# A change to a kernel

A Trainium2 kernel in raw Bass. Each change is traced through the code before it is run; then its result is given, and at the end why.

## The inputs

From the reference program:

~~~python
kernel_name = 'mk_adaln_ffn_d1_seqx_r4_30d875'
~~~

The reference program's inputs, by name, type and shape:

~~~text
x: float32 [2, 1024, 256]
cond_1024: float32 [2, 256]
L0_cond_weight: float32 [256, 256]
L0_ffn_router_w: float32 [8, 256]
L0_ffn_router_b: float32 [8]
L0_ffn_lang_w: float32 [4, 256]
L0_ffn_lang_b: float32 [4]
L0_ffn_w1: float32 [8, 256, 1024]
L0_ffn_b1: float32 [8, 1024]
L0_ffn_w2: float32 [8, 1024, 256]
L0_ffn_b2: float32 [8, 256]
~~~

## The kernel

This version passes the check below. Parts that the changes do not touch are left out, as marked.

~~~python
from contextlib import ExitStack
import concourse.bass as bass
from concourse import mybir
F32, F16 = mybir.dt.float32, mybir.dt.float16
F8 = mybir.dt.float8e4
BF16 = mybir.dt.bfloat16
I16, I32, U32 = mybir.dt.int16, mybir.dt.int32, mybir.dt.uint32
ALU, ACT, AX = mybir.AluOpType, mybir.ActivationFunctionType, mybir.AxisListType
ON_PE, ON_DVE = mybir.EngineType.PE, mybir.EngineType.DVE
RED = bass.bass_isa.ReduceOp
P = 128
NB, SEQ, D = 2, 1024, 256
E, L, F = 8, 4, 1024
NR = E + L
N = NB * SEQ
T = N // P
TB = T // NB
K = 2
NT = N * K // P + E - 1
WIDE = range(E, NT)
KD, KF = D // P, F // P
GH = KF // 2
ROW = D + E
ROW16 = 2 * ROW
EPS = 1e-8
HALF = KD * F
SLOTS = 4
# ... lines 28 to 34 stand in the diff
SPLIT_ORDER = (0, 2, 4, 6, 9, 8, 3, 7, 11, 1, 10, 12, 13, 14, 15, 5)
# ... lines 36 to 51 stand in the diff
FIELD_SCALE = 268 - 64
FIELD_GELU = 27
FIELD_MAX = 254
ULP = float(1 << 23)
ROUND = 1.5 * ULP
FIELD_H = 389 - 127
FIELD_HB = 267
FIELD_O = 113 + 64
C_GELU, C_H, C_O, C_P, NCUR = KF, KF + 1, KF + 2, KF + 3, KF + 4
def adaln_moe(nc, x, cond, cw, rw, rb, lw, lb, w1, b1, w2, b2, out):
    y_rows = nc.dram_tensor("y_rows", (N + P, ROW), F32, kind="Internal").ap()
    x_tiles = x.rearrange("b (p t) d -> p b t d", p=P)
    y_tiles = y_rows[0:N, :].rearrange("(b p t) r -> p b t r", b=NB, p=P)
# ... lines 65 to 67 left out
    with ctx:
        def sb(name, shape, dt=F32):
            return ctx.enter_context(nc.sbuf_tensor(name, shape, dt))
        def sem(name):
            return ctx.enter_context(nc.semaphore(name))
        wsp = sb("wsp", [P, E, 4 * HALF], F16)
# ... lines 74 to 83 left out
        def carve(n):
            at[0] += n
            assert at[0] <= 2 * HALF
            return scratch[:, at[0] - n:at[0]]
# ... lines 88 to 94 stand in the diff
        y_halves = payh[:, :, 0:2 * D].rearrange("p t (s n) -> p t s n", s=2)
        ident = sb("ident", [P, P])
        ident16 = sb("ident16", [P, P], F16)
        tri = sb("tri", [P, P], F16)
        ones = sb("ones", [P, P], F16)
        ones32 = sb("ones32", [P, P])
# ... lines 101 to 106 left out
        before = sb("before", [P, E, E])
# ... lines 108 to 115 left out
        RL = rows[0:NR, 1, 0:D]
        biasr = sb("biasr", [P, NR])
        R = sb("R", [P, KD, NR])
# ... lines 119 to 131 left out
        ymax = sb("ymax", [P, 2])
        yt = sb("yt", [P, 1], I32)
        yscale = sb("yscale", [P, 1])
        bmx = sb("bmx", [P, E])
        bm8 = sb("bm8", [E, 1])
# ... lines 137 to 139 left out
        yg = sb("yg", [P, 2])
        s1 = sb("s1", [P, 5, T])
        pe1 = sb("pe1", [P, 3, T])
        M16 = sb("M16", [P, T, E], F16)
        Mt = sb("Mt", [P, E], F16)
        tl = sb("tl", [P, 2, E])
# ... lines 146 to 151 left out
        warm = sb("warm", [P, 1])
# ... lines 153 to 163 left out
        lg, lpp, le = share(T, NR), share(T, L + 1), share(T, L)
# ... lines 165 to 167 left out
        pex = payv[:, :, D:ROW]
# ... lines 169 to 174 left out
        ohv = onehot[:, :].rearrange("p (s c) -> p s c", s=P)
        xwords = onehot[:, 0:RING * 2 * D].bitcast(F32).rearrange("p (r n) -> p r n", r=RING)
        xsp = onehot[:, 0:RING * 2 * D].rearrange("p (r s k n) -> p r s k n", r=RING, s=2, k=KD)
# ... lines 178 to 184 stand in the diff
        cond_in = sem("cond_in"); cw_in = sem("cw_in"); rl_in = sem("rl_in"); b1_in = sem("b1_in"); bias_in = sem("bias_in")
        x_in = [sem(f"x_in{c}") for c in range(len(XCHUNKS) - 1)]
        w_in = [sem(f"w_in{i}") for i in range(max(PLACE) + 1)]
        b2_in = sem("b2_in"); pads_out = sem("pads_out"); x_copied = sem("x_copied"); y_written = sem("y_written")
        p_written = sem("p_written")
        cond_psum = sem("cond_psum"); wt_psum = sem("wt_psum"); wt_ready = sem("wt_ready"); rl_psum = sem("rl_psum")
        sq_ready = sem("sq_ready"); v_psum = sem("v_psum"); v_ready = sem("v_ready"); v_root = sem("v_root")
        d_ready = sem("d_ready"); rd_ready = sem("rd_ready"); d_psum = sem("d_psum"); wr_psum = sem("wr_psum")
# ... lines 193 to 199 stand in the diff
        te_ready = sem("te_ready")
        w_sq = sem("w_sq"); w_max = sem("w_max"); w_raw = sem("w_raw"); w_rounded = sem("w_rounded")
        gram_done, w_psum, w_scaled, w_t = (
            [sem(f"{name}{g}") for g in range(len(GROUPS))] for name in ("gram_done", "w_psum", "w_scaled", "w_t"))
        w_high = sem("w_high"); w_split = sem("w_split")
        tab_ready = sem("tab_ready"); field_h = sem("field_h"); field_o = sem("field_o")
        dve_step = sem("dve_step"); cur_ready = sem("cur_ready")
        gathered = [sem(f"gathered{r}") for r in range(ROWS)]
        t_done = sem("t_done"); turned = [sem(f"turned{r}") for r in range(RING)]; x_split = sem("x_split")
        l1_done = sem("l1_done"); gelu_done = sem("gelu_done"); h_high0 = sem("h_high0"); h_high1 = sem("h_high1")
        h_split = sem("h_split"); l2_done = sem("l2_done"); o_sum = sem("o_sum"); o_read = sem("o_read"); o_ready = sem("o_ready"); o_last = sem("o_last")
        added = sem("added")
# ... lines 212 to 237 left out
            return len([i for i in range(TURNED, j + 1) if i % RING == j % RING])
        def wait_turned(eng, j):
            if j < TURNED:
# ... lines 241 to 246 stand in the diff
                skip_runtime_bounds_check_because="te counts experts and is cut off at the last one")
            return values
        def lookup(engine):
            known = {}
            def expert(j):
                if j < E:
                    return j
                if j not in known:
                    n = min(BATCH, NT - j)
                    known.update(zip(range(j, j + n), experts_of(engine, j, n)))
                return known[j]
# ... lines 258 to 260 left out
        def _(sp):
            sp.dma_start(W, cw.rearrange("(k p) d -> p k d", p=P)).then_inc(cw_in, 16)
            for c in range(len(XCHUNKS) - 1):
                t0, t1 = XCHUNKS[c], XCHUNKS[c + 1]
                sp.dma_start(xin[:, t0:t1, :], x_tiles[:, t0 // TB, t0 % TB:t0 % TB + t1 - t0, :]).then_inc(x_in[c], 16)
            sp.dma_start(b1r[:, :], b1.rearrange("e (c p) -> (e c) p", p=P)).then_inc(b1_in, 16)
            sp.dma_start(biasr[:, 0:E], rb.rearrange("(a n) -> a n", a=1).broadcast_to([P, E])).then_inc(bias_in, 16)
            sp.dma_start(biasr[:, E:NR], lb.rearrange("(a n) -> a n", a=1).broadcast_to([P, L])).then_inc(bias_in, 16)
            def load_weights(n):
                for m in earlier(n):
                    wait_split(sp, m)
                src = (w1_v if n % 2 == 0 else w2_v)[n // 2]
                dst = staged(n).rearrange("p (k a) d -> p k (a d)", k=KD if n % 2 == 0 else KF)
                sp.dma_start(dst, src).then_inc(w_in[PLACE[n]], 16)
            for n in (0, 4, 2, 11, 8, 6):
                load_weights(n)
            sp.wait_ge(zero_ready, 1)
# ... lines 278 to 284 stand in the diff
                    sp.wait_ge(xt_psum, T // 2)
                    sp.wait_ge(x_max, len(XCHUNKS) - 1)
# ... lines 287 to 292 stand in the diff
            sp.dma_start(b2bc[:, :, :].rearrange("p e d -> p (e d)"),
                         b2.rearrange("(a e) d -> a (e d)", a=1).broadcast_to([P, E * D])).then_inc(b2_in, 16)
            for j in range(RING):
                sp.wait_ge(gathered[j], 16)
# ... lines 297 to 299 left out
            for b in range(NB):
                sp.dma_start(out[b * SEQ:(b + 1) * SEQ, :], x[b]).then_inc(x_copied, 16)
# ... lines 302 to 304 left out
            for j in range(TURNED, NT):
                sp.wait_ge(gathered[j % ROWS], 16 * (j // ROWS + 1))
                sp.wait_ge(l1_done, 2 * (j - RING) + 2)
# ... lines 308 to 311 left out
        def _(pool):
# ... lines 313 to 324 left out
            g.memset(before[:, :, :], float(P)).then_inc(consts, 1)
            g.iota(tok1[:, :], pattern=[[0, K], [SEQ, NB], [1, TB]], base=1, channel_multiplier=TB).then_inc(consts, 1)
# ... lines 327 to 336 left out
            g.tensor_copy(ident16[:, :], ident[:, :]).then_inc(consts2, 1)
            g.tensor_copy(padf[:, :], padi[:, :]).then_inc(consts2, 1)
            g.tensor_copy(tok16[:, :], tok1[:, :]).then_inc(consts2, 1)
            g.tensor_copy(homes[:, :], eids[:, :]).then_inc(consts2, 1)
# ... lines 341 to 348 stand in the diff
                                ALU.add).then_inc(w_rounded, 1)
                pool.wait_ge(w_rounded, g_ + 1)
                g.tensor_scalar(of_group(wscale, g_).bitcast(I32), of_group(wround, g_), -ULP,
                                (FIELD_SCALE + 1 + ROUND) * ULP, ALU.mult, ALU.add).then_inc(w_scaled[g_], 1)
                for n in GROUPS[g_]:
# ... lines 354 to 371 stand in the diff
                                     ).then_inc(gathered[j % ROWS], 16)
            pool.wait_ge(y_written, 16 * 4)
            pool.wait_ge(p_written, 16 * NB)
            pool.wait_ge(pads_out, 32)
            pool.wait_ge(idx_ready, 1)
            def gather_next(j):
                wait_turned(pool, j - ROWS)
                pool.wait_ge(cur_ready, j - ROWS + 1)
# ... lines 380 to 385 stand in the diff
                if j + ROWS + AHEAD < NT:
                    gather_next(j + ROWS + AHEAD)
# ... lines 388 to 394 left out
                if j == 0:
                    pool.wait_ge(x_copied, 16 * NB)
                else:
                    pool.wait_ge(added, 16 * j)
                g.indirect_dma_start(out=out, out_offset=bass.IndirectOffsetOnAxis(ap=idx[:, j:j + 1], axis=0),
                                     in_=outb[:, j % OUTS, :], in_offset=None,
                                     compute_op=ALU.add).then_inc(added, 16)
            pool.wait_ge(added, 16 * NT)
        @block.tensor
        def _(pe):
            mm, tr = nc.tensor.matmul, nc.tensor.transpose
            def keep_warm(n, bank, width):
                for _ in range(n):
                    mm(ps[:, bank, 512 - width:512], ones[:, :], ones[:, 0:1].broadcast_to([P, width]), start=True, stop=True)
# ... lines 409 to 415 left out
            for o in range(KD):
                for k in range(KD):
                    last = tr(ps[:, 0, (o * KD + k) * P:(o * KD + k + 1) * P], W[:, k, o * P:(o + 1) * P], ident[:, :])
            last.then_inc(wt_psum, 1)
            pe.wait_ge(sq_ready, 1)
            for o in range(KD):
                for k in range(KD):
                    last = mm(ps[:, RB, o * NB:(o + 1) * NB], Wsq[:, k, o * P:(o + 1) * P], ysq[:, k, :],
# ... lines 424 to 426 left out
            for k in range(KD):
                last = tr(ps[:, 1, k * NR:(k + 1) * NR], RL[:, k * P:(k + 1) * P], ident[0:NR, 0:NR])
            last.then_inc(rl_psum, 1)
            def transpose_x(q):
                if 2 * q in XCHUNKS:
                    pe.wait_ge(x_in[XCHUNKS.index(2 * q)], 16)
                if q >= 2:
                    pe.wait_ge(xt_ready, q - 1)
                for t in range(2):
                    for k in range(KD):
                        last = tr(ps[:, 6 + q % 2, (t * KD + k) * P:(t * KD + k + 1) * P],
                                  xin[:, 2 * q + t, k * P:(k + 1) * P], ident[:, :])
                last.then_inc(xt_psum, 1)
# ... lines 440 to 442 left out
            for b in range(NB):
                for o in range(KD):
                    last = mm(ps[:, 3, b * D + o * P:b * D + (o + 1) * P],
                              dcol[:, o, b:b + 1].broadcast_to([P, P]), ident[:, :], start=True, stop=True)
            last.then_inc(d_psum, 1)
# ... lines 448 to 450 left out
            for k in range(KD):
                for o in range(KD):
                    last = mm(ps[:, LB, k * NB * NR:(k + 1) * NB * NR], WT[:, o, k * P:(k + 1) * P],
# ... lines 454 to 465 stand in the diff
                for h in range(g):
                    if GRAM_BANKS[h] == GRAM_BANKS[g]:
                        if h < EARLY_GROUPS:
                            pe.wait_ge(w_raw, h + 1)
                        else:
                            pe.wait_ge(w_scaled[h], 1)
                if GRAM_BANKS[g] == SB:
                    pe.wait_ge(nfb_ready, 1)
                for i, n in enumerate(GROUPS[g]):
                    pe.wait_ge(w_in[PLACE[n]], 16 * (len(earlier(n)) + 1))
                    half = staged_flat(n).bitcast(BF16).rearrange("p (a two) -> p a two", two=2)
                    for c in range(HALF // P):
                        cols = half[:, c * P:(c + 1) * P, 1]
                        last = mm(ps[:, GRAM_BANKS[g], i * P:(i + 1) * P], cols, cols, start=(c == 0),
                                  stop=(c == HALF // P - 1))
                last.then_inc(gram_done[g], 1)
            def sum_squares(g):
                if g < EARLY_GROUPS:
                    pe.wait_ge(w_sq, sum(len(h) for h in GROUPS[0:g + 1]))
                else:
                    pe.wait_ge(w_max, g - EARLY_GROUPS + 1)
                mm(ps[:, GRAM_BANKS[g], WS:WS + len(GROUPS[g])], ones32[:, :], of_group(wsum, g), start=True,
                   stop=True).then_inc(w_psum[g], 1)
            pe.wait_ge(consts, 11)
# ... lines 490 to 523 stand in the diff
                if h:
                    mm(place.rearrange("p (t e) -> p t e", e=E), ones[:, :],
                       homes[:, :].rearrange("p (a e) -> p a e", a=1).broadcast_to([P, T, E]), start=False, stop=False)
                for t in range(T - 1):
# ... lines 528 to 545 stand in the diff
                if j:
                    pe.wait_ge(x_split, j)
                row = rows[:, j % ROWS, 0:D].bitcast(F16)
                to = ps[:, XB, 0:D].bitcast(F16)
                for q in range(2 * KD):
                    last = tr(to[:, q * P:(q + 1) * P], row[:, q * P:(q + 1) * P], ident16[:, :])
                last.then_inc(t_done, 1)
            def up_step(j, g, c):
                e = expert(j)
                steps = [(0, 0, 0), (0, 0, 1), (0, 1, 0), (0, 1, 1), (1, 0, 0), (1, 1, 0)]
                for q, (w, k, part) in enumerate(steps):
                    o = w * HALF + k * F + (g * GH + c) * P
                    last = mm(ps[:, HB + (2 * j + g) % RING, c * P:(c + 1) * P],
# ... lines 559 to 561 left out
            def down_step(j, g, c):
# ... lines 563 to 572 left out
                for q, (part, w, width) in enumerate(steps):
                    last = mm(ps[:, OB + j % 2, 0:width], hsp[:, (2 * j + g) % NH, part, c, :],
# ... lines 575 to 577 left out
            def blocks(up, down):
# ... lines 579 to 605 left out
                        down_last = down_step(*down, c)
                if up is not None:
# ... lines 608 to 620 stand in the diff
                if NT - 4 < j < NT - 1:
                    blocks(None, (j - 1, 1))
# ... lines 623 to 636 left out
        def _(act):
# ... lines 638 to 640 left out
            act.dma_start(RL[E:NR, :], lw).then_inc(rl_in, 16)
            act.wait_ge(warm_ready, 1)
            a.activation(warm[:, :], warm[:, :], ACT.Sqrt)
            act.wait_ge(wt_psum, 1)
            a.activation(WT.rearrange("p o i -> p (o i)"), ps[:, 0, :], ACT.Copy).then_inc(wt_ready, 1)
            act.wait_ge(v_ready, 1)
            a.activation(dv[:, 1, :], dv[:, 0, :], ACT.Sqrt).then_inc(v_root, 1)
            def copy_xt(q):
# ... lines 649 to 659 stand in the diff
                    k = column(n)
                    if k >= 2:
                        act.wait_ge(w_sq, k - 1)
                    a.activation(gjunk[:, k % 2, :], ps[:, GRAM_BANKS[g], i * P:(i + 1) * P], ACT.Relu,
                                 accum_out=wsum[:, k:k + 1], saturate=False).then_inc(w_sq, 1)
            def copy_sums(g):
                act.wait_ge(w_psum[g], 1)
                a.activation(of_group(wraw, g), ps[:, GRAM_BANKS[g], WS:WS + len(GROUPS[g])], ACT.Copy).then_inc(w_raw, 1)
            def split_high(n):
                if n in (8, 9):
                    act.wait_ge(idx_ready, 1)
                    act.wait_ge(te_ready, 1)
                    act.wait_ge(p_ready, 1)
                if n in (10, 11):
                    wait_split(act, 6)
                    wait_split(act, 8)
                if n in (12, 13):
                    wait_split(act, 3)
                    wait_split(act, 7)
                    act.wait_ge(l2_done, 2)
                if n in (14, 15):
                    wait_split(act, 1)
                    wait_split(act, 9)
                    wait_split(act, 13)
                    act.wait_ge(l2_done, 1)
                act.wait_ge(w_in[PLACE[n]], 16 * (len(earlier(n)) + 1))
# ... lines 686 to 714 stand in the diff
            def high_h(j):
                act.wait_ge(gelu_done, 2 * j + 1)
                a.activation(hsp[:, 2 * j % NH, 0, :, :].rearrange("p c n -> p (c n)"), h32[:, 0, :], ACT.Copy,
                             scale=cur[:, j % CURS, C_H:C_H + 1]).then_inc(h_high0, 1)
            def gelus(j, g):
# ... lines 720 to 724 left out
                for c in range(GH):
                    cc = g * GH + c
                    to = hraw[:, (2 * j + g) % NH, c, :] if j < DIRECT else h32[:, g, c * P:(c + 1) * P]
                    last = a.activation(to, ps[:, HB + (2 * j + g) % RING, c * P:(c + 1) * P], ACT.Gelu,
                                        bias=cur[:, j % CURS, cc:cc + 1], scale=cur[:, j % CURS, C_GELU:C_GELU + 1])
                last.then_inc(gelu_done, 1)
                if j >= DIRECT and g == 0:
                    high_h(j)
            def weigh(j):
                r = j % OUTS
# ... lines 735 to 750 stand in the diff
                    split_high(n)
            weigh(NT - 2)
            weigh(NT - 1)
        @block.vector
        def _(dve):
            v = nc.vector
            steps = [0]
            def step(ins):
                steps[0] += 1
                ins.then_inc(dve_step, 1)
                dve.wait_ge(dve_step, steps[0])
# ... lines 762 to 783 left out
            for b in range(NB):
                last = v.tensor_tensor(Rd[:, :, b, :], R[:, :, :], dcol[:, :, b:b + 1].broadcast_to([P, KD, NR]), ALU.mult)
# ... lines 786 to 800 left out
            for b in range(NB):
                last = v.tensor_tensor(Wyr[:, b, :, D:], wr[:, b, :, :], ys[:, :, b:b + 1].broadcast_to([P, KD, NR]), ALU.mult)
            last.then_inc(wyr_ready, 1)
            for c in range(2, len(XCHUNKS) - 1):
                max_of_x(c)
            dve.wait_ge(b1_psum, 1)
            step(v.tensor_copy(tab[:, :, 0:KF], ps[:, SB, BM:BM + E * KF].rearrange("p (e c) -> p e c", e=E)))
# ... lines 808 to 824 stand in the diff
                v.tensor_reduce(of_group(wsum, g), ps[:, GRAM_BANKS[g], 0:m * P].rearrange("p (h c) -> p h c", h=m),
                                AX.X, ALU.max).then_inc(w_max, 1)
            def scale_weights(g):
                dve.wait_ge(w_psum[g], 1)
                step(v.tensor_scalar(of_group(wround, g), ps[:, GRAM_BANKS[g], WS:WS + len(GROUPS[g])].bitcast(I32), 2.0 ** -24,
                                     ROUND, ALU.mult, ALU.add))
                v.tensor_scalar(of_group(wscale, g).bitcast(I32), of_group(wround, g), -ULP,
                                (FIELD_SCALE + 1 + ROUND) * ULP, ALU.mult, ALU.add).then_inc(w_scaled[g], 1)
                for n in GROUPS[g]:
                    c = column(n)
                    last = v.tensor_scalar(wt[:, n:n + 1], wround[:, c:c + 1], -(ROUND + 1), 1.0, ALU.add, ALU.mult)
                last.then_inc(w_t[g], 1)
            def split_low(n):
                hi, lo = parts_of(n)
                dve.wait_ge(w_high, SPLIT_ORDER.index(n) + 1)
                v.scalar_tensor_tensor(out=lo, in0=staged(n), scalar=wscale[:, column(n):column(n) + 1], in1=hi,
                                       op0=ALU.mult, op1=ALU.subtract).then_inc(w_split, 1)
            def scale_of_b1(t):
                if t == 0:
                    dve.wait_ge(bm_psum, 1)
                    v.tensor_reduce(bm8[:, :], ps[0:E, SB, 256:256 + P], AX.X, ALU.max).then_inc(b1_max, 1)
                if t == 8:
                    dve.wait_ge(bs_psum, 1)
                    step(v.tensor_scalar(bfield[:, :], ps[:, SB, BS:BS + E].bitcast(I32), 23, None,
# ... lines 849 to 871 stand in the diff
            step(v.tensor_tensor(lpp[:, :, 0:L], le[:, :, :], over(s1[:, 2, :], L), ALU.mult))
            step(v.tensor_tensor(le[:, :, :], lpp[:, :, 0:L], lpp[:, :, 1:L + 1], ALU.add))
            for q in range(E // L):
# ... lines 875 to 880 stand in the diff
                step(v.tensor_tensor(eq[:, :, :], logits, over(s1[:, m, :], E), ALU.is_equal))
                step(v.tensor_tensor(eq[:, :, :], eq[:, :, :], each(first[:, :]), ALU.mult))
# ... lines 883 to 898 stand in the diff
            step(v.tensor_reduce(base[:, 0, :], tmask[:, :, :], AX.X, ALU.add))
            step(v.tensor_tensor(base[:, 1, :], base[:, 0, :], over_base[:, :], ALU.add))
            dve.wait_ge(ranked, 1)
            step(v.scalar_tensor_tensor(out=eq[:, :, :], in0=ps[:, RB, 0:T * E].rearrange("p (t e) -> p t e", e=E),
                                        scalar=float(P), in1=each(base[:, 1, :]), op0=ALU.is_ge, op1=ALU.mult))
            step(v.tensor_tensor(eq[:, :, :], ps[:, RB, T * E:2 * T * E].rearrange("p (t e) -> p t e", e=E), eq[:, :, :],
                                 ALU.add))
            step(v.tensor_tensor(own[:, :, :, :], oh[:, :, :, :], eq[:, :, :].rearrange(
                "p (a t) e -> p a t e", a=1).broadcast_to([P, K, T, E]), ALU.mult))
            with nc.allow_low_precision(reason="slots are whole numbers below 2^13"):
# ... lines 909 to 914 stand in the diff
            v.tensor_tensor(tilehot[:, :, :], iota[:, 0:NT, :], every(1, NT), ALU.is_equal).then_inc(tile_hot, 1)
# ... lines 916 to 925 stand in the diff
            step(v.tensor_scalar(padv[:, :], ps[:, MB, 0:NT], 0.0, padf[:, 0:1], ALU.is_equal, ALU.mult))
            v.scalar_tensor_tensor(out=idx[:, :], in0=ps[:, MB, 0:NT], scalar=-1.0, in1=padv[:, :],
                                   op0=ALU.add, op1=ALU.add).then_inc(idx_ready, 1)
            step(v.tensor_tensor(cmp[:, :, :], tiles_i[:, :, :],
                                 ends[0:1, 1:2, :].broadcast_to([1, NT - E, E]), ALU.is_ge))
            step(v.tensor_reduce(tef[:, :], cmp[:, :, :], AX.X, ALU.add))
            v.tensor_scalar(te[:, E:NT], tef[:, :], float(E - 1), None, ALU.min).then_inc(te_ready, 1)
# ... lines 933 to 952 left out
            expert = lookup(ON_DVE)
# ... lines 954 to 972 left out
            def low_h(j, g):
                hi, lo = parts_of_h(j, g)
                dve.wait_ge(h_high1 if g else h_high0, j - DIRECT + 1)
                v.scalar_tensor_tensor(out=lo, in0=h32[:, g, :], scalar=cur[:, j % CURS, C_H:C_H + 1], in1=hi,
                                       op0=ALU.mult, op1=ALU.subtract).then_inc(h_split, 1)
            def rows_out(j):
# ... lines 979 to 984 left out
                if j < DIRECT:
                    v.tensor_tensor(outb[:, r, :], ps[:, OB + j % 2, 0:D], b2bc[:, e, :], ALU.add).then_inc(o_read, 1)
                    return
                v.scalar_tensor_tensor(out=outb[:, r, :], in0=ps[:, OB + j % 2, 0:D], scalar=cur[:, j % CURS, C_O:C_O + 1],
                                       in1=b2bc[:, bass.ds(e, 1), :].rearrange("p a d -> p (a d)"),
                                       op0=ALU.mult, op1=ALU.add).then_inc(o_sum if j in WIDE else o_read, 1)
                if j in WIDE:
                    dve.wait_ge(o_sum, WIDE.index(j) + 1)
# ... lines 993 to 1002 stand in the diff
                if j > NT - 4:
                    rows_out(j - 1)
# ... lines 1005 to 1055 left out
~~~

## The check

Each version is built for the chip and then run in the instruction-level simulator with its race detector on. The run must end, and the outputs must be finite and agree with the reference within bounds. A version can fail by a data race, a semaphore race, a deadlock, NaN or inf, wrong values, a read of memory that it has not written, or a refusal by the build. The simulator fills memory that was never written with NaN and refuses most reads of bytes that still belong to an earlier tile.

## Change 1, to the kernel above

~~~diff
--- before.py
+++ after.py
@@ -28,7 +28,6 @@
 RING = 3
 OUTS = 5
 ROWS = 5
-WARM = 10
 AHEAD = 2
 DIRECT = 3
 PLACE = (0, 4, 3, 8, 2, 3, 7, 9, 6, 5, 2, 1, 0, 5, 1, 2)
@@ -36,16 +35,16 @@
 HIGHS = {0: (0, 2, 4, 6, 9), 1: (8, 3), 2: (7,), 3: (11,), 5: (1, 10), 7: (12,), 9: (13,), 11: (14,), 13: (15,), 15: (5,)}
 LOWS = {1: (4,), 2: (6, 9, 8, 3), 3: (7,), 4: (11,), 5: (1, 10), 7: (12,), 9: (13,), 11: (14,), 13: (15,), 15: (5,)}
 GROUPS = ((0, 2, 4), (6, 8, 11), (1, 9), (3, 7), (10, 12), (5, 13), (14, 15))
-GRAM_BANKS = (7, 5, 6, 7, 5, 7, 5)
+GRAM_BANKS = (7, 5, 3, 7, 5, 7, 5)
 EARLY_GROUPS = 3
 GRAMS = {4: 4, 7: 5, 9: 6}
 XACT = 5
 TURNED = 7
 CURS = 5
-BANKS_Y = 5
-WIDTH_Y = D + NR
+Y_BANKS = (0, 1, 3)
+ROWS_AT = {"in": (0, 1), "best": (2, 3), "second": (4, 5), "picked": (6, 7), "slots": (8, 9), "tiles": (10, 11), "half": (12, 13), "hot": (14, 15)}
 XCHUNKS = (0, 2, 4, 8, 12, 16)
-BATCH = 31
+BATCH = 8
 NH = 2 * RING
 BIG = 1e30
 MAGIC = 1.5 * float(1 << 23)
@@ -88,7 +87,7 @@
         W = carve(KD * D).rearrange("p (k d) -> p k d", k=KD)
         WT = carve(KD * D).rearrange("p (o i) -> p o i", o=KD)
         Wsq = carve(KD * D).rearrange("p (k d) -> p k d", k=KD)
-        Wyr = carve(NB * KD * WIDTH_Y).rearrange("p (b k n) -> p b k n", b=NB, k=KD)
+        Wyr = carve(NB * KD * (D + NR)).rearrange("p (b k n) -> p b k n", b=NB, k=KD)
         payv = pay[:, :].rearrange("p (t r) -> p t r", t=T)
         payh = pay[:, :].bitcast(F16).rearrange("p (t r) -> p t r", t=T)
         xT = payv[:, :, 0:D]
@@ -178,7 +177,7 @@
         outb = onehot[:, RING * 2 * D:(RING + OUTS) * 2 * D].bitcast(F32).rearrange("p (r n) -> p r n", r=OUTS)
         ps = ctx.enter_context(nc.psum_tensor("ps", [P, 8, 512], F32))
         HB, OB, XB, MB, SB, LB, RB = 0, 3, 6, 4, 5, 4, 2
-        YMAX, YS, BM, BS, WS = 0, 128, 192, 384, 400
+        YMAX, YS, BM, BS, WS, CT = 0, 128, 192, 384, 400, 448
         ones_ready = sem("ones_ready"); ident_set = sem("ident_set"); ident_ready = sem("ident_ready")
         warm_ready = sem("warm_ready"); zero_ready = sem("zero_ready")
         consts = sem("consts"); iota_ready = sem("iota_ready"); consts2 = sem("consts2")
@@ -193,7 +192,8 @@
         wyr_ready = sem("wyr_ready"); b1_psum = sem("b1_psum"); b1_ready = sem("b1_ready"); b1_max = sem("b1_max"); bm_psum = sem("bm_psum"); bs_psum = sem("bs_psum"); nfb_ready = sem("nfb_ready")
         xt_psum = sem("xt_psum"); xt_ready = sem("xt_ready"); x_max = sem("x_max"); x_bound = sem("x_bound"); ym_ready = sem("ym_ready")
         ym_psum = sem("ym_psum"); y_max = sem("y_max"); ys_psum = sem("ys_psum"); ys_ready = sem("ys_ready")
-        y_psum = sem("y_psum"); y_high = sem("y_high"); y_split = sem("y_split"); lg_read = sem("lg_read")
+        y_psum = sem("y_psum"); y_high = sem("y_high"); y_low = sem("y_low")
+        lg_psum = sem("lg_psum"); lg_ready = sem("lg_ready")
         lang_in = sem("lang_in"); lang_exp = sem("lang_exp"); best = sem("best"); second = sem("second"); p_in = sem("p_in")
         p_exp = sem("p_exp"); p_sum = sem("p_sum"); p_inv = sem("p_inv"); picked = sem("picked"); p_ready = sem("p_ready"); counted = sem("counted"); ranked = sem("ranked")
         tile_hot = sem("tile_hot"); tok_hot = sem("tok_hot"); hot_ready = sem("hot_ready"); mapped = sem("mapped"); idx_ready = sem("idx_ready")
@@ -241,6 +241,9 @@
                 eng.wait_ge(t_done, j + 1)
             else:
                 eng.wait_ge(turned[j % RING], 16 * times_turned(j))
+        def low_of_y(engine, t):
+            return engine.scalar_tensor_tensor(out=y_halves[:, t, 1, :], in0=ps[:, Y_BANKS[t % 3], 0:D], scalar=yscale[:, 0:1],
+                                               in1=y_halves[:, t, 0, :], op0=ALU.mult, op1=ALU.subtract)
         def experts_of(engine, j, n):
             _, values = nc.values_load_multi_w_load_instructions(
                 te[0:1, bass.ds(j, n)], engines=(engine,), min_val=0, max_val=E - 1,
@@ -278,7 +281,7 @@
             sp.dma_start(y_rows[N:N + P, :], rows[:, 0, :]).then_inc(pads_out, 16)
             sp.dma_start(out[N:N + P, :], rows[:, 0, 0:D]).then_inc(pads_out, 16)
             for c in range(4):
-                sp.wait_ge(y_split, 4 * c + 4)
+                sp.wait_ge(y_low, 4 * c + 4)
                 sp.dma_start(y_tiles[:, c // 2, c % 2 * 4:c % 2 * 4 + 4, 0:D],
                              payv[:, 4 * c:4 * c + 4, 0:D]).then_inc(y_written, 16)
                 if c == 0:
@@ -287,6 +290,9 @@
                     load_weights(1)
                 if c == 1:
                     load_weights(9)
+                    sp.wait_ge(p_ready, 1)
+                    for b in range(NB):
+                        sp.dma_start(y_tiles[:, b, :, D:ROW], payv[:, b * TB:(b + 1) * TB, D:ROW]).then_inc(p_written, 16)
             load_weights(3)
             load_weights(7)
             sp.wait_ge(p_written, 16 * NB)
@@ -341,8 +347,6 @@
             g.iota(iota[:, :, :], pattern=[[1, P], [0, K * T]], base=0, channel_multiplier=0).then_inc(iota_ready, 1)
             def over(ap, n):
                 return ap.rearrange("p (t a) -> p t a", a=1).broadcast_to([P, T, n])
-            pool.wait_ge(best, 1)
-            g.tensor_tensor(pex, lg[:, :, 0:E], over(s1[:, 3, :], E), ALU.subtract).then_inc(p_in, 1)
             def scale_early(g_):
                 pool.wait_ge(w_raw, g_ + 1)
                 g.tensor_scalar(of_group(wround, g_), of_group(wraw, g_).bitcast(I32), 2.0 ** -24, ROUND, ALU.mult,
@@ -354,18 +358,15 @@
                     c = column(n)
                     last = g.tensor_scalar(wt[:, n:n + 1], wround[:, c:c + 1], -(ROUND + 1), 1.0, ALU.add, ALU.mult)
                 last.then_inc(w_t[g_], 1)
-            scale_early(0)
+            pool.wait_ge(best, 1)
+            g.tensor_tensor(pex, lg[:, :, 0:E], over(s1[:, 3, :], E), ALU.subtract).then_inc(p_in, 1)
             pool.wait_ge(second, 1)
             g.tensor_tensor(pe1[:, 0, :], s1[:, 4, :], s1[:, 3, :], ALU.subtract).then_inc(p_in, 1)
             pool.wait_ge(p_exp, 2)
             g.tensor_scalar(pe1[:, 2, :], pe1[:, 1, :], 1.0, None, ALU.add).then_inc(p_sum, 1)
             pool.wait_ge(p_inv, 1)
             g.tensor_tensor(pex, pex, over(pe1[:, 1, :], E), ALU.mult).then_inc(p_ready, 1)
-            pool.wait_ge(p_ready, 1)
-            for b in range(NB):
-                g.dma_start(y_tiles[:, b, :, D:ROW], payv[:, b * TB:(b + 1) * TB, D:ROW]).then_inc(p_written, 16)
-            scale_early(1)
-            scale_early(2)
+            scale_early(0)
             def gather(j):
                 g.indirect_dma_start(out=rows[:, j % ROWS, :], out_offset=None, in_=y_rows,
                                      in_offset=bass.IndirectOffsetOnAxis(ap=idx[:, j:j + 1], axis=0)
@@ -380,6 +381,10 @@
                 gather(j)
             for j in range(ROWS):
                 gather(j)
+                if j == 2:
+                    scale_early(1)
+                if j == 3:
+                    scale_early(2)
             for j in range(ROWS, ROWS + AHEAD):
                 gather_next(j)
             for j in range(NT):
@@ -454,12 +459,17 @@
                               Rd[:, o, :, :].rearrange("p b n -> p (b n)"), start=(o == 0), stop=(o == KD - 1))
             last.then_inc(wr_psum, 1)
             transpose_x(3)
+            def logits(t):
+                pe.wait_ge(xt_ready, t // 2 + 1)
+                for k in range(KD):
+                    last = mm(ps[:, LB, t * NR:(t + 1) * NR], xT[:, t, k * P:(k + 1) * P], Wyr[:, t // TB, k, D:],
+                              start=(k == 0), stop=(k == KD - 1))
+                return last
             def rows_of_y(t):
-                pe.wait_ge(xt_ready, t // 2 + 1)
-                if t >= BANKS_Y:
-                    pe.wait_ge(lg_read, t - BANKS_Y + 1)
+                if t >= 3:
+                    pe.wait_ge(y_low, t - 2)
                 for k in range(KD):
-                    last = mm(ps[:, t % BANKS_Y, 0:WIDTH_Y], xT[:, t, k * P:(k + 1) * P], Wyr[:, t // TB, k, :],
+                    last = mm(ps[:, Y_BANKS[t % 3], 0:D], xT[:, t, k * P:(k + 1) * P], Wyr[:, t // TB, k, 0:D],
                               start=(k == 0), stop=(k == KD - 1))
                 last.then_inc(y_psum, 1)
             def gram(g):
@@ -490,34 +500,28 @@
             pe.wait_ge(consts2, 6)
             pe.wait_ge(wyr_ready, 1)
             for t in range(T):
-                rows_of_y(t)
-                if t == 1:
+                last = logits(t)
+                if t in (1, 3, 5, 7):
+                    transpose_x(4 + t // 2)
+                if t == 8:
                     pe.wait_ge(b1_in, 16)
                     tr(ps[:, SB, BM:BM + E * KF], b1r[:, :], ident[0:E * KF, 0:E * KF]).then_inc(b1_psum, 1)
-                    transpose_x(4)
-                if t == 3:
-                    transpose_x(5)
+                if t == 13:
                     pe.wait_ge(ym_ready, 1)
                     tr(ps[0:1, SB, YMAX:YMAX + P], ysm[:, :], ident[:, :]).then_inc(ym_psum, 1)
-                if t == 4:
-                    pe.wait_ge(y_max, 1)
-                    mm(ps[:, SB, YS:YS + 1], ones32[0:1, :], ymax[0:1, 1:2], start=True, stop=True).then_inc(ys_psum, 1)
-                    transpose_x(6)
-                    transpose_x(7)
-                    pe.wait_ge(b1_ready, 1)
-                    pe.wait_ge(ys_ready, 1)
-                    tr(ps[0:E, SB, 256:256 + P], bmx[:, :], ident[:, :]).then_inc(bm_psum, 1)
-                if t == 7:
-                    pe.wait_ge(b1_max, 1)
-                    mm(ps[:, SB, BS:BS + E], bm8[:, 0:1].broadcast_to([E, P]), ident[0:E, 0:E], start=True,
-                       stop=True).then_inc(bs_psum, 1)
-            gram(0)
-            gram(1)
-            sum_squares(0)
-            pe.wait_ge(lg_read, T)
-            keep_warm(5, 1, 512)
+            last.then_inc(lg_psum, 1)
+            rows_of_y(0)
+            pe.wait_ge(y_max, 1)
+            mm(ps[:, SB, YS:YS + 1], ones32[0:1, :], ymax[0:1, 1:2], start=True, stop=True).then_inc(ys_psum, 1)
+            rows_of_y(1)
+            rows_of_y(2)
+            pe.wait_ge(b1_ready, 1)
+            pe.wait_ge(ys_ready, 1)
+            tr(ps[0:E, SB, 256:256 + P], bmx[:, :], ident[:, :]).then_inc(bm_psum, 1)
+            for t in range(3, 9):
+                rows_of_y(t)
             pe.wait_ge(picked, 1)
-            mm(ps[:, 3, 0:E], ones[:, :], Mt[:, :], start=True, stop=True).then_inc(counted, 1)
+            mm(ps[:, LB, CT:CT + E], ones[:, :], Mt[:, :], start=True, stop=True).then_inc(counted, 1)
             for h in range(2):
                 place = ps[:, RB, h * T * E:(h + 1) * T * E]
                 mm(place, tri[:, :], M16[:, :, :].rearrange("p t e -> p (t e)"), start=True, stop=False)
@@ -528,18 +532,27 @@
                     last = mm(place[:, (t + 1) * E:T * E].rearrange("p (a e) -> p a e", e=E), ones[:, :],
                               M16[:, t:t + 1, :].broadcast_to([P, T - 1 - t, E]), start=False, stop=(t == T - 2))
             last.then_inc(ranked, 1)
-            sum_squares(1)
-            gram(2)
-            keep_warm(4, 1, 512)
-            sum_squares(2)
+            for t in range(9, 13):
+                rows_of_y(t)
+            pe.wait_ge(b1_max, 1)
+            mm(ps[:, SB, BS:BS + E], bm8[:, 0:1].broadcast_to([E, P]), ident[0:E, 0:E], start=True, stop=True).then_inc(bs_psum, 1)
+            gram(0)
+            rows_of_y(13)
+            rows_of_y(14)
+            sum_squares(0)
+            rows_of_y(15)
             pe.wait_ge(tok_hot, 1)
             for q in range(4):
                 pe.wait_ge(hot_ready, q + 1)
                 for c in range(q * K * T // 4, (q + 1) * K * T // 4):
                     last = mm(ps[:, MB, 0:NT], ohv[:, :, c], tilehot[:, :, c], start=(c == 0), stop=(c == K * T - 1))
             last.then_inc(mapped, 1)
+            gram(1)
+            pe.wait_ge(y_low, T)
+            gram(2)
+            sum_squares(1)
             gram(3)
-            keep_warm(WARM, 1, 512)
+            sum_squares(2)
             expert = lookup(ON_PE)
             def transpose_rows(j):
                 pe.wait_ge(gathered[j % ROWS], 16 * (j // ROWS + 1))
@@ -608,13 +621,13 @@
                     up_last.then_inc(l1_done, 1)
                 if down is not None and down[1] == 1:
                     down_last.then_inc(l2_done, 1)
+            pe.wait_ge(te_ready, 1)
+            expert(E)
             transpose_rows(0)
             blocks((0, 0), None)
             transpose_rows(1)
             blocks((0, 1), None)
             sum_squares(3)
-            pe.wait_ge(te_ready, 1)
-            expert(E)
             for j in range(NT):
                 if j + 2 < TURNED:
                     transpose_rows(j + 2)
@@ -649,11 +662,9 @@
                 act.wait_ge(xt_psum, q + 1)
                 a.activation(xT[:, 2 * q:2 * q + 2, :], ps[:, 6 + q % 2, :].rearrange("p (t n) -> p t n", t=2),
                              ACT.Copy).then_inc(xt_ready, 1)
-            for q in range(4):
+            for q in range(T // 2):
                 copy_xt(q)
             a.activation(warm[:, :], dv[:, 0, 0:1], ACT.Exp)
-            copy_xt(4)
-            copy_xt(5)
             def gram_sums(g):
                 act.wait_ge(gram_done[g], 1)
                 for i, n in enumerate(GROUPS[g]):
@@ -686,29 +697,30 @@
                 act.wait_ge(w_scaled[group_of(n)], 1)
                 a.activation(parts_of(n)[0], staged(n), ACT.Copy,
                              scale=wscale[:, column(n):column(n) + 1]).then_inc(w_high, 1)
-            act.wait_ge(ys_ready, 1)
-            for t in range(T):
+            def high_of_y(t):
                 act.wait_ge(y_psum, t + 1)
-                a.activation(y_halves[:, t, 0, :], ps[:, t % BANKS_Y, 0:D], ACT.Copy, scale=yscale[:, 0:1]).then_inc(y_high, 1)
-                if t in (2, 4):
-                    copy_xt(5 + t // 2)
+                a.activation(y_halves[:, t, 0, :], ps[:, Y_BANKS[t % 3], 0:D], ACT.Copy, scale=yscale[:, 0:1]).then_inc(y_high, 1)
             act.wait_ge(lang_in, 1)
             a.activation(le[:, :, :], lpp[:, :, 0:L], ACT.Exp).then_inc(lang_exp, 1)
-            gram_sums(0)
-            copy_sums(0)
+            act.wait_ge(ys_ready, 1)
+            for t in range(7):
+                high_of_y(t)
             act.wait_ge(p_in, 2)
             a.activation(pex, pex, ACT.Exp).then_inc(p_exp, 1)
             a.activation(pe1[:, 1, :], pe1[:, 0, :], ACT.Exp).then_inc(p_exp, 1)
+            a.activation(warm[:, :], pe1[:, 0, 0:1], ACT.Gelu)
+            for t in range(7, 13):
+                high_of_y(t)
+            gram_sums(0)
+            high_of_y(13)
+            high_of_y(14)
+            copy_sums(0)
+            high_of_y(15)
+            split_high(0)
+            split_high(2)
             gram_sums(1)
-            a.activation(warm[:, :], pe1[:, 0, 0:1], ACT.Gelu)
-            split_high(0)
             copy_sums(1)
             gram_sums(2)
-            split_high(2)
-            copy_sums(2)
-            split_high(4)
-            split_high(6)
-            split_high(9)
             def copy_x(j):
                 act.wait_ge(t_done, j + 1)
                 a.activation(xwords[:, j % RING, :], ps[:, XB, 0:D], ACT.Copy).then_inc(x_split, 1)
@@ -735,16 +747,19 @@
                 act.wait_ge(o_read, j + 1)
                 a.activation(outb[:, r, :], outb[:, r, :], ACT.Copy, scale=cur[:, j % CURS, C_P:NCUR]).then_inc(o_last, 1)
             copy_x(0)
+            copy_sums(2)
             copy_x(1)
+            split_high(4)
             gelus(0, 0)
+            split_high(6)
             for j in range(NT):
-                if j == NT - 1:
-                    weigh(NT - 3)
                 gelus(j, 1)
                 if j + 2 < XACT:
                     copy_x(j + 2)
                 for n in HIGHS.get(2 * j + 1, ()):
                     split_high(n)
+                if j == NT - 2:
+                    weigh(NT - 3)
                 if j + 1 < NT:
                     gelus(j + 1, 0)
                 for n in HIGHS.get(2 * j + 2, ()):
@@ -808,17 +823,6 @@
             dve.wait_ge(x_max, len(XCHUNKS) - 1)
             v.tensor_reduce(ysm[:, :], xmax[:, :], AX.X, ALU.max).then_inc(ym_ready, 1)
             v.tensor_reduce(bmx[:, :], tab[:, :, 0:KF], AX.X, ALU.max, apply_absolute_value=True).then_inc(b1_ready, 1)
-            dve.wait_ge(ym_psum, 1)
-            v.tensor_reduce(ymax[0:1, 0:1], ps[0:1, SB, YMAX:YMAX + P], AX.X, ALU.max).then_inc(x_bound, 1)
-            dve.wait_ge(x_bound, 1)
-            v.scalar_tensor_tensor(out=ymax[0:1, 1:2], in0=ymax[0:1, 0:1], scalar=float(D), in1=ymax[0:1, 0:1],
-                                   op0=ALU.mult, op1=ALU.mult).then_inc(y_max, 1)
-            dve.wait_ge(ys_psum, 1)
-            step(v.tensor_scalar(yt[:, :], ps[:, SB, YS:YS + 1].bitcast(I32), 24, None, ALU.logical_shift_right))
-            v.tensor_scalar(yscale[:, :].bitcast(I32), yt[:, :], -ULP, FIELD_SCALE * ULP, ALU.mult,
-                            ALU.add).then_inc(ys_ready, 1)
-            v.tensor_scalar(yg[:, 0:1], yt[:, :], -float(FIELD_GELU), None, ALU.add)
-            step(v.tensor_scalar(yg[:, 1:2], yt[:, :], -1.0, float(FIELD_H), ALU.mult, ALU.add))
             def gram_max(g):
                 m = len(GROUPS[g])
                 dve.wait_ge(gram_done[g], 1)
@@ -849,23 +853,35 @@
                                          ALU.logical_shift_right))
                     v.tensor_scalar(nfb[:, :], bfield[:, :], -float(FIELD_HB), -float(FIELD_MAX), ALU.add,
                                     ALU.max).then_inc(nfb_ready, 1)
-            dve.wait_ge(bias_in, 32)
-            for t in range(T):
-                dve.wait_ge(y_high, t + 1)
-                v.scalar_tensor_tensor(out=y_halves[:, t, 1, :], in0=ps[:, t % BANKS_Y, 0:D], scalar=yscale[:, 0:1],
-                                       in1=y_halves[:, t, 0, :], op0=ALU.mult, op1=ALU.subtract).then_inc(y_split, 1)
-                v.tensor_tensor(lg[:, t, :], ps[:, t % BANKS_Y, D:WIDTH_Y], biasr[:, :], ALU.add).then_inc(lg_read, 1)
-                scale_of_b1(t)
+            dve.wait_ge(ym_psum, 1)
+            v.tensor_reduce(ymax[0:1, 0:1], ps[0:1, SB, YMAX:YMAX + P], AX.X, ALU.max).then_inc(x_bound, 1)
+            dve.wait_ge(x_bound, 1)
+            v.scalar_tensor_tensor(out=ymax[0:1, 1:2], in0=ymax[0:1, 0:1], scalar=float(D), in1=ymax[0:1, 0:1],
+                                   op0=ALU.mult, op1=ALU.mult).then_inc(y_max, 1)
             lang, route = lg[:, :, E:NR], lg[:, :, 0:E]
             def over(ap, n):
                 return ap.rearrange("p (t a) -> p t a", a=1).broadcast_to([P, T, n])
             def each(ap):
                 return ap.rearrange("p (a e) -> p a e", a=1).broadcast_to([P, T, E])
+            def low_rows(name):
+                for t in ROWS_AT[name]:
+                    dve.wait_ge(y_high, t + 1)
+                    low_of_y(v, t).then_inc(y_low, 1)
             dve.wait_ge(consts, 11)
             dve.wait_ge(consts2, 6)
-            dve.wait_ge(lg_read, T)
+            dve.wait_ge(bias_in, 32)
+            dve.wait_ge(lg_psum, 1)
+            v.tensor_tensor(lg[:, :, :], ps[:, LB, 0:T * NR].rearrange("p (t n) -> p t n", t=T), biasr[:, :].rearrange(
+                "p (a n) -> p a n", a=1).broadcast_to([P, T, NR]), ALU.add).then_inc(lg_ready, 1)
+            dve.wait_ge(lg_ready, 1)
             step(v.tensor_reduce(s1[:, 0, :], lang, AX.X, ALU.max))
             v.tensor_tensor(lpp[:, :, 0:L], lang, over(s1[:, 0, :], L), ALU.subtract).then_inc(lang_in, 1)
+            dve.wait_ge(ys_psum, 1)
+            step(v.tensor_scalar(yt[:, :], ps[:, SB, YS:YS + 1].bitcast(I32), 24, None, ALU.logical_shift_right))
+            v.tensor_scalar(yscale[:, :].bitcast(I32), yt[:, :], -ULP, FIELD_SCALE * ULP, ALU.mult,
+                            ALU.add).then_inc(ys_ready, 1)
+            v.tensor_scalar(yg[:, 0:1], yt[:, :], -float(FIELD_GELU), None, ALU.add)
+            step(v.tensor_scalar(yg[:, 1:2], yt[:, :], -1.0, float(FIELD_H), ALU.mult, ALU.add))
             dve.wait_ge(lang_exp, 1)
             step(v.tensor_reduce(s1[:, 1, :], le[:, :, :], AX.X, ALU.add))
             step(v.reciprocal(s1[:, 2, :], s1[:, 1, :]))
@@ -875,6 +891,7 @@
                 last = v.scalar_tensor_tensor(out=route[:, :, q * L:(q + 1) * L], in0=le[:, :, :], scalar=0.1,
                                               in1=route[:, :, q * L:(q + 1) * L], op0=ALU.mult, op1=ALU.add)
             step(last)
+            low_rows("in")
             def pick(k, logits, m, found):
                 v.tensor_reduce(s1[:, m, :], logits, AX.X, ALU.max).then_inc(found, 1)
                 dve.wait_ge(found, 1)
@@ -883,16 +900,20 @@
                 step(v.tensor_reduce(s1[:, 1, :], eq[:, :, :], AX.X, ALU.max))
                 step(v.tensor_tensor(oh[:, k, :, :], eq[:, :, :], over(s1[:, 1, :], E), ALU.is_equal))
             pick(0, route, 3, best)
+            scale_of_b1(0)
+            low_rows("best")
             step(v.scalar_tensor_tensor(out=r2[:, :, :], in0=oh[:, 0, :, :], scalar=-BIG, in1=route,
                                         op0=ALU.mult, op1=ALU.add))
             pick(1, r2[:, :, :], 4, second)
+            low_rows("second")
             step(v.tensor_tensor(M16[:, :, :], oh[:, 0, :, :], oh[:, 1, :, :], ALU.add))
             with nc.allow_low_precision(reason="counts of at most 16"):
                 v.tensor_reduce(Mt[:, :], M16[:, :, :].rearrange("p t e -> p e t"), AX.X, ALU.add).then_inc(picked, 1)
             dve.wait_ge(p_sum, 1)
             v.reciprocal(pe1[:, 1, :], pe1[:, 2, :]).then_inc(p_inv, 1)
+            low_rows("picked")
             dve.wait_ge(counted, 1)
-            step(v.tensor_scalar(tl[:, 0, :], ps[:, 3, 0:E], -(P / 2 + 0.5), 1.0 / P, ALU.add, ALU.mult))
+            step(v.tensor_scalar(tl[:, 0, :], ps[:, LB, CT:CT + E], -(P / 2 + 0.5), 1.0 / P, ALU.add, ALU.mult))
             step(v.tensor_scalar(tl[:, 1, :], tl[:, 0, :], MAGIC, MAGIC, ALU.add, ALU.max))
             step(v.scalar_tensor_tensor(out=tmask[:, :, :], in0=tl[:, 1:2, :].broadcast_to([P, E, E]), scalar=-MAGIC,
                                         in1=before[:, :, :], op0=ALU.add, op1=ALU.mult))
@@ -909,6 +930,7 @@
                 step(v.tensor_reduce(slot[:, 0, :], own[:, :, :, :].rearrange("p k t e -> p (k t) e"), AX.X, ALU.add))
             v.tensor_scalar(slot[:, 2, :], slot[:, 0, :], P - 1, None, ALU.bitwise_and)
             step(v.tensor_scalar(slot[:, 1, :], slot[:, 0, :], 7, None, ALU.logical_shift_right))
+            low_rows("slots")
             def every(q, n):
                 return slot[:, q:q + 1, :].broadcast_to([P, n, K * T])
             dve.wait_ge(iota_ready, 1)
@@ -916,10 +938,15 @@
             dve.wait_ge(tile_hot, 1)
             v.tensor_tensor(tilehot[:, :, :], tilehot[:, :, :], tok16[:, :].rearrange("p (a c) -> p a c", a=1).broadcast_to(
                 [P, NT, K * T]), ALU.mult).then_inc(tok_hot, 1)
+            low_rows("tiles")
             for q in range(4):
                 c0, c1 = q * K * T // 4, (q + 1) * K * T // 4
                 v.tensor_tensor(ohv[:, :, c0:c1], iota[:, :, c0:c1], slot[:, 2:3, c0:c1].broadcast_to([P, P, c1 - c0]),
                                 ALU.is_equal).then_inc(hot_ready, 1)
+                if q == 1:
+                    low_rows("half")
+            low_rows("hot")
+            scale_of_b1(8)
             step(v.tensor_scalar(ends[0:1, 0, :], tl[0:1, 1, :], -MAGIC, float(P), ALU.add, ALU.mult))
             step(v.tensor_tensor(ends[0:1, 1, :], ends[0:1, 0, :], base[0:1, 0, :], ALU.add))
             dve.wait_ge(mapped, 1)
@@ -993,10 +1020,10 @@
                     v.scalar_tensor_tensor(out=outb[:, r, :], in0=ps[:, OB + j % 2, D:2 * D], scalar=cur[:, j % CURS, C_O:C_O + 1],
                                            in1=outb[:, r, :], op0=ALU.mult, op1=ALU.add).then_inc(o_read, 1)
             gelu_table(0, 3)
-            gram_max(3)
             split_low(0)
             expert_table(0)
             split_low(2)
+            gram_max(3)
             expert_table(1)
             scale_weights(3)
             for j in range(NT):
~~~

### Trace

1. Hunks in order.
- Constants: `WARM`, `BANKS_Y` and `WIDTH_Y` go. `GRAM_BANKS[2]` goes from 6 to 3, `Y_BANKS = (0, 1, 3)` and `ROWS_AT` arrive, `BATCH` becomes 8.
- `Wyr` keeps its size. `CT = 448`. Semaphores `y_low`, `lg_psum`, `lg_ready` replace `y_split`, `lg_read`. `low_of_y` is a helper.
- SP: waits on `y_low`; the two `p_written` DMAs move here from Pool.
- Pool: `scale_early(0)` moves after `p_ready`; `scale_early(1)` and `(2)` move between the gathers.
- PE: `logits(t)` in bank 4, `rows_of_y` in banks 0, 1, 3, counts at column 448 of bank 4, grams interleaved, `keep_warm` calls removed, `expert(E)` earlier.
- ACT: all `copy_xt` first, `high_of_y`, the order of `gram_sums`, `copy_sums` and `split_high`, the place of `weigh(NT - 3)`.
- DVE: one `lg` add, `low_rows(...)` spread through the routing, `scale_of_b1` moved, `gram_max(3)` later.

2. Logits. NR = 12, so `ps[:, LB, t * NR:(t + 1) * NR]` ends at column 192 of bank 4. Each t runs k = 0 with start and k = 1 without, and no other group opens in bank 4 between them. The bits cleared for other t belong to finished groups, so their data stays. `lg_psum` is on the last matmul, and the Trainium skill's TensorE page says matmuls complete in program order. The DVE waits on it before reading. `biasr` is covered by `dve.wait_ge(bias_in, 32)`. Closed.

3. Can `high_of_y(t)` overwrite x before it is read? `y_halves[:, t]` covers the bytes of `xT[:, t]`. All logits are issued before `rows_of_y(0)`, and ACT waits `y_psum` t+1, so both PE readers of row t have completed. Closed.

4. Bank reuse of y. Row 3 waits `y_low` 1 for bank 0, row 8 waits 6, row 15 waits 13. The low step itself waits for `y_high` t+1, so both readers are finished. `gram(2)` in bank 3 follows `pe.wait_ge(y_low, T)`. Closed for collisions.

5. Can the new interleave block? DVE supplies 2 lows after "in", 4 after "best", 6 after "second", which satisfies row 8. `picked` follows, PE counts and ranks, and "picked" needs `y_high` 8, given by row 7 after ACT passes `p_in` 2. "slots" needs row 9 (waits 7), "tiles" needs row 11 (waits 9), row 12 waits 10. `gram(0)` comes next, rows 13 and 14 wait 11 and 12, and "half" needs `y_high` 14, issued after `gram_sums(0)`. Row 15 waits 13 and `copy_sums(0)` gets its `w_psum[0]` before row 15. "hot" follows. `nfb_ready` comes from `scale_of_b1(8)`, whose `bs_psum` precedes `gram(0)`. No cycle in the routing part.

6. Bank 5 sequence: b1 transpose at t = 8, read before `ym_ready`; the YMAX transpose at t = 13 waits `ym_ready`; the YS matmul waits `y_max`; the bm transpose waits `ys_ready`, after the `yt` step; BS waits `b1_max`; `gram(1)` waits `nfb_ready`. Bank 4: the count follows `picked`, which follows the `lg` read; `mapped` follows `tok_hot`, which follows the DVE read at CT. Closed.

7. SP. At c = 1 it waits `p_ready`, which depends on `picked`, `p_sum` and `p_inv`, none of which needs SP's later loads. `p_written` reaches 16 · 2 = 32 and Pool waits 32. The DMA page's completion rule, full increment means landed, is kept. Closed.

8. Pool's `scale_early(2)` waits `w_raw` 3. That is `copy_sums(2)`, placed after `copy_x(0)`, which needs gather 0. Gathers 0 to 3 are issued before that wait. PE reaches `transpose_rows(0)` after `gram(3)`, which needs `w_raw` 1 and the loads of 3 and 7. No cycle.

9. ACT weight splits, counted. Before: explicit `split_high(0)`, `(2)`, `(4)`, `(6)`, `(9)`, then the loop over `HIGHS.get(2 * j + 1)` and `HIGHS.get(2 * j + 2)`, keys 1 upward: 8, 3, 7, 11, 1, 10, 12, 13, 14, 15, 5. That is 5 + 11 = 16 increments of `w_high`. After: explicit `split_high(0)` and `(2)` before `gram_sums(1)`, `(4)` after `copy_x(1)`, `(6)` after `gelus(0, 0)`. The diff deletes `split_high(9)` and adds it nowhere.

10. Is 9 reached otherwise? It stands only in `HIGHS[0]`, and the loop asks for keys 1, 2, 3 and on, never 0. Lines left out inside `gelus` are unchanged; had they split 9, the passing version would do it twice. The third ACT hunk's header, 16 to 19 lines, matches its 5 additions and 2 deletions, so nothing is hidden there. The second goes from 29 to 30, and its printed new side counts 30. `w_high` can therefore reach at most 4 + 11 = 15.

11. Consequence on the DVE: `dve.wait_ge(w_high, SPLIT_ORDER.index(n) + 1)`. `LOWS[2]` is (6, 9, 8, 3). For 9 the threshold is 5, now met by `split_high(8)`, so `split_low(9)` would subtract a high part that nobody produced. For 8 the threshold 6 is met by the split of 3. For 3 the threshold 7 needs `split_high(7)`, which sits behind `gelus(1, 0)`. For 5, index 15, the threshold is 16 and can never be met. The DVE stops there at the latest.

12. Could the stale high part be reported first? `hi` of 9 lies in memory that `split_high` guards for 8 and 9 with `idx_ready`, `te_ready` and `p_ready`, so routing data seems to have lived there. Whether all of it was written depends on `parts_of` and `share`, which are left out. A NaN or unwritten-read report is possible; the missing sixteenth increment is certain on every schedule.

13. Remaining: `weigh(NT - 3)` at j = NT - 2 precedes `gelus(NT - 1, 0)`; its `o_read` NT - 2 comes from rows of tile NT - 3. PE's `NT - 4 < j < NT - 1` block supplies that down work early, and the finding does not rest on it.

14. Ranking: the missing `split_high(9)` leaves `w_high` at 15 at most against a wait for 16, so a hang is certain if nothing else stops the run. Second comes the read of the unproduced high half of weight 9, as NaN or as an unwritten read. The forecast is a deadlock.

Verdict before the run: it deadlocks (chance of passing: 3 in 100).

### Result

The version read memory that it had not written, or went out of bounds.

~~~text
RuntimeError: Attempt to read data for sbuf tensor wsp (id: 6) accessed memory that's partially uninitialized
~~~

## Trying a fix

Steps 9 to 11 found it: `split_high(9)` is missing, so `split_high(8)` meets threshold 5 and `split_low(9)` likely reads the unwritten high half in `wsp`. A repair must restore that call as fifth in `SPLIT_ORDER`, between the calls for 6 and 8.

~~~diff
--- before.py
+++ after.py
@@ -753,4 +753,5 @@
             gelus(0, 0)
             split_high(6)
+            split_high(9)
             for j in range(NT):
                 gelus(j, 1)
~~~

ACT again issues sixteen high splits in `SPLIT_ORDER`, so each DVE threshold names its own split and weight 5 reaches 16. The new call waits for `w_scaled[2]`, which follows the earlier `copy_sums(2)`, and for `idx_ready`, `te_ready` and `p_ready`, none of which needs it. The remaining risk is a race or a deadlock in the reordered parts that the early stop hid; it looks smaller than the fault cured. Chance of passing: 87 in 100.

The patched version passed the check.

The run bears out the missing call; it does not identify the reader in the message. The patched version was not run on a chip. The patch cures the fault. Putting 9 first in `HIGHS[1]` would give the same order of splits. "A repair must restore that call as fifth" holds only while `SPLIT_ORDER` stays as printed.

## Why change 1 failed

The rule that an unwritten read stops the run comes from the check; the order comes from the code. A wait on `w_high` counts splits and cannot tell which weight was split. Before the change, the explicit `split_high(9)` after `split_high(6)` made the fifth increment the one that `split_low(9)` needs.

A chip would be harmed: `split_low(9)` would use leftover bytes as the high part, and the DVE's last wait on `w_high` could never be met (not run).

The trace in hindsight. Step 14 went wrong, and the verdict with it; steps 9 to 11 had the cause. Step 12 rightly says "A NaN or unwritten-read report is possible; the missing sixteenth increment is certain", but step 14 draws from it that the hang ranks first. Certainty was put in place of order. Weight 9 stands in `LOWS[2]` and weight 5 only in `LOWS[15]`, so the read through `in1=hi` comes long before the wait for 16.

Step 12 also left room for earlier routing data to fill the high part, from the waits `if n in (8, 9)`. Those waits suggest that some shared bytes are freed for 8 or 9, not that all of weight 9's high part was ever written. The check refuses even a partly unwritten read, and of the printed lines only `split_high(9)` is known to write that whole part; `parts_of` is left out. Only full earlier coverage could have spared the reader, and that was not established.

To carry over. When a change moves producers between explicit calls and a keyed schedule, list every call and every key the loop really asks for against the consumers' order. With a counting semaphore, a missing producer lets the next increment release its consumer, so look at that early read before the final count that cannot be met.
